# A change to a kernel

A Trainium2 kernel in Tile for eight cores. Each change is traced through the code before it is run; then its result is given, and at the end why.

## The inputs

From the reference program:

~~~python
kernel_name = 'mk_adj_preln_d4_adj_r2_9d6167'
~~~

The reference program's inputs, by name, type and shape, before any split over the cores:

~~~text
x: bfloat16 [4096, 128]
adj: bfloat16 [4096, 4096]
L0_gnn_t: bfloat16 [1]
L0_gnn_alpha: bfloat16 [1]
L0_gnn_W: bfloat16 [128, 128]
L0_gnn_b: bfloat16 [128]
L1_gnn_ff0_w: bfloat16 [2, 128, 128]
L1_gnn_ff1_w: bfloat16 [2, 128, 128]
L1_gnn_attn_w: bfloat16 [2, 256]
L1_gnn_g1: bfloat16 [128]
L1_gnn_b1: bfloat16 [128]
L1_gnn_g2: bfloat16 [128]
L1_gnn_b2: bfloat16 [128]
L2_gnn_cmt_weight: bfloat16 [4096]
L2_gnn_W: bfloat16 [128, 128]
L2_gnn_a: bfloat16 [256]
~~~

## The kernel

This version passes the check below.

~~~python
from concourse import mybir
import concourse.bass as bass
BF = mybir.dt.bfloat16
F32 = mybir.dt.float32
ALU = mybir.AluOpType
ACT = mybir.ActivationFunctionType
GROUPS = [list(range(8))]
PW = 132
BIG = 1e30
SYNC = mybir.DependencyInfo(mybir.DependencyClass.Sync, mybir.DependencyReason.DATA)
def input_shard_spec():
    return {"x": (("core_a", "core_b", "hbm"), None)}
def kernel(tc, ins, outs):
    nc = tc.nc
    V, S, G, T = nc.vector, nc.scalar, nc.gpsimd, nc.tensor
    adj, x = ins["adj"], ins["x"]
    with tc.sbuf_pool(name="sb", bufs=1) as sb, tc.sbuf_pool(name="wk", bufs=2) as wk, \
            tc.psum_pool(name="pacc", bufs=1) as pacc, tc.psum_pool(name="pm", bufs=4) as pm:
        def bank(dt=F32, n=512):
            return pm.tile([128, n], dt, name="bank")
        def acc4():
            return pacc.tile([128, 4, 512], F32, name="acc4")
        x_own = sb.tile([128, 4, 128], BF, name="x_own")
        nc.scalar.dma_start(out=x_own[:], in_=x[:, :].rearrange("(p q) f -> p q f", q=4))
        w0 = sb.tile([128, 128], BF, name="w0")
        nc.scalar.dma_start(out=w0[:], in_=ins["L0_gnn_W"][:, :])
        al = sb.tile([128, 1], BF, name="al")
        nc.sync.dma_start(out=al[:], in_=ins["L0_gnn_alpha"][:].unsqueeze(0).broadcast_to((128, 1)))
        bb = sb.tile([128, 128], BF, name="bb")
        nc.scalar.dma_start(out=bb[:], in_=ins["L0_gnn_b"][:].unsqueeze(0).broadcast_to((128, 128)))
        pid = nc.sync.partition_id()
        arow = adj[bass.ds(pid * 512, 512), :].rearrange("(p q) c -> p q c", q=4)
        ccol = adj[:, bass.ds(pid * 512, 512)].rearrange("(r p q) c -> r p q c", r=8, q=4)
        A = []
        for c in range(8):
            t = sb.tile([128, 4, 512], BF, name=f"A{c}", tag=f"A{c}")
            nc.sync.dma_start(out=t[:], in_=arow[:, :, c * 512:(c + 1) * 512])
            A.append(t)
        ident = sb.tile([128, 128], BF, name="ident")
        V.memset(ident[:], 0.0)
        G.affine_select(out=ident[:], in_=ident[:], pattern=[[-1, 128]], compare_op=ALU.not_equal, fill=1.0, base=0, channel_multiplier=1)
        cst = sb.tile([128, 4], F32, name="cst")
        V.memset(cst[:, 0:1], 1e-5)
        V.memset(cst[:, 1:2], 1e-10)
        V.memset(cst[:, 2:3], -1.0)
        eps, eps2, m1 = cst[:, 0:1], cst[:, 1:2], cst[:, 2:3]
        def load_small(ap, shape, name):
            t = sb.tile(shape, BF, name=name)
            nc.gpsimd.dma_start(out=t[:], in_=ap)
            return t
        ff0 = load_small(ins["L1_gnn_ff0_w"][:, :, :].rearrange("k o f -> o k f"), [128, 2, 128], "ff0")
        ff1 = load_small(ins["L1_gnn_ff1_w"][:, :, :].rearrange("k o f -> o k f"), [128, 2, 128], "ff1")
        w2 = load_small(ins["L2_gnn_W"][:, :], [128, 128], "w2")
        aw = sb.tile([128, 2, 2], BF, name="aw")
        a2 = sb.tile([128, 2], BF, name="a2")
        gb = sb.tile([128, 4], BF, name="gb")
        with nc.allow_non_contiguous_dma(reason="tiny vectors"):
            nc.gpsimd.dma_start(out=aw[:], in_=ins["L1_gnn_attn_w"][:, :].rearrange("k (s c) -> c k s", s=2))
            nc.gpsimd.dma_start(out=a2[:], in_=ins["L2_gnn_a"][:].rearrange("(s c) -> c s", s=2))
            for i, n in enumerate(["g1", "b1", "g2", "b2"]):
                nc.gpsimd.dma_start(out=gb[:, i:i + 1], in_=ins["L1_gnn_" + n][:].unsqueeze(1))
        def bc(t):
            return t.unsqueeze(2).broadcast_to((128, 4, 128))
        def stats(src, mv, q):
            st = wk.tile([128, 6], F32, name="st", bufs=4)
            V.bn_stats(st[:], src)
            V.bn_aggr(mv[:, q, :], st[:])
        def exchange(evs, emit):
            with tc.collective(replica_groups=GROUPS, shared_outs=[e[:] for e in evs], sems=len(evs)) as cc:
                incs = [cc.remote_dma_broadcast_einops(e[:], emit(i), remote_sem=cc.sems[i], repeat="R p f -> S p R f") for i, e in enumerate(evs)]
                for i, e in enumerate(evs):
                    cc.wait_inc(cc.sems[i], incs[i], acquire=[e[:]])
        def evset(name, w=PW, n=4):
            return [sb.tile([128, 8, w], BF, name=f"{name}{i}", tag=f"ev{w}_{i}", bufs=2 if w == PW else 1) for i in range(n)]
        def rsqrt(mvv, name, bias):
            sd = wk.tile([128, 4], F32, name="sd")
            S.activation(out=sd[:], in_=mvv, func=ACT.Sqrt, bias=bias, scale=1.0)
            rs = sb.tile([128, 4], F32, name=name)
            V.reciprocal(rs[:], sd[:])
            return rs
        p = bank(BF, 128)
        T.transpose(p[:], w0[:], ident[:])
        w0T = sb.tile([128, 128], BF, name="w0T")
        S.copy(w0T[:], p[:])
        al2 = sb.tile([128, 2], F32, name="al2")
        V.tensor_copy(al2[:, 0:1], al[:])
        V.tensor_scalar(out=al2[:, 1:2], in0=al2[:, 0:1], scalar1=-1.0, scalar2=1.0, op0=ALU.mult, op1=ALU.add)
        ab = sb.tile([128, 2, 128], F32, name="ab")
        V.tensor_scalar(out=ab[:, 0, :], in0=bb[:], scalar1=al2[:, 0:1], scalar2=None, op0=ALU.mult)
        al1e = sb.tile([128, 1], F32, name="al1e")
        V.tensor_scalar(out=al1e[:], in0=al2[:, 1:2], scalar1=1e-30, scalar2=None, op0=ALU.add)
        V.tensor_scalar(out=ab[:, 1, :], in0=bb[:], scalar1=al1e[:], scalar2=None, op0=ALU.mult)
        mv0 = sb.tile([128, 4, 2], F32, name="mv0")
        g0 = sb.tile([128, 4, 128], BF, name="g0")
        for q in range(4):
            stats(x_own[:, q, :], mv0, q)
            V.tensor_scalar(out=g0[:, q, :], in0=x_own[:, q, :], scalar1=mv0[:, q, 0:1], scalar2=0.0, op0=ALU.subtract, op1=ALU.max)
        rs0 = rsqrt(mv0[:, :, 1], "rs0", eps)
        ra = sb.tile([128, 2, 4], F32, name="ra")
        V.tensor_scalar(out=ra[:, 0, :], in0=rs0[:], scalar1=al2[:, 0:1], scalar2=None, op0=ALU.mult)
        V.tensor_scalar(out=ra[:, 1, :], in0=rs0[:], scalar1=al2[:, 1:2], scalar2=None, op0=ALU.mult)
        pay0 = sb.tile([128, 4, PW], BF, name="pay0")
        own0 = sb.tile([128, 4, PW], BF, name="own0")
        V.tensor_copy(pay0[:, :, 128:129], al2[:, 0:1].unsqueeze(1).broadcast_to((128, 4, 1)))
        V.tensor_copy(own0[:, :, 128:129], al1e[:].unsqueeze(1).broadcast_to((128, 4, 1)))
        V.memset(pay0[:, :, 129:132], 0.0)
        ev0 = evset("ev0")
        pt = bank(BF, 512)
        pv0 = bank()
        for q in range(4):
            T.transpose(pt[:, q * 128:(q + 1) * 128], g0[:, q, :], ident[:])
        gT0 = sb.tile([128, 512], BF, name="gT0")
        V.tensor_copy(gT0[:, 0:256], pt[:, 0:256])
        S.copy(gT0[:, 256:512], pt[:, 256:512])
        for q in range(4):
            T.matmul(pv0[:, q * 128:(q + 1) * 128], gT0[:, q * 128:(q + 1) * 128], w0T[:], start=True, stop=True)
        def emit0(q):
            V.scalar_tensor_tensor(out=pay0[:, q, 0:128], in0=pv0[:, q * 128:(q + 1) * 128], scalar=ra[:, 0, q:q + 1], in1=ab[:, 0, :], op0=ALU.mult, op1=ALU.add)
            return pay0[:, q, :]
        exchange(ev0, emit0)
        for q in range(4):
            V.scalar_tensor_tensor(out=own0[:, q, 0:128], in0=pv0[:, q * 128:(q + 1) * 128], scalar=ra[:, 1, q:q + 1], in1=ab[:, 1, :], op0=ALU.mult, op1=ALU.add)
        adjT = sb.tile([128, 32, 512], BF, name="adjT", tag="adjT")
        maskT = sb.tile([128, 32, 512], BF, name="maskT")
        Av = [t[:].rearrange("i q (p s) -> i q s p", s=4) for t in A]
        o0 = acc4()
        def l0_mm(r, qs, ss, first, stop):
            for q in qs:
                for s in ss:
                    T.matmul(o0[:, q, 0:129], adjT[:, s * 8 + r, q * 128:(q + 1) * 128], ev0[s][:, r, 0:129], start=False, stop=stop and s == 3)
        def l0_tr(r):
            for s in range(4):
                pb = bank(BF, 512)
                for q in range(4):
                    T.transpose(pb[:, q * 128:(q + 1) * 128], Av[r][:, q, s, :], ident[:])
                if s % 2 == 0:
                    V.tensor_copy(adjT[:, s * 8 + r, :], pb[:])
                else:
                    S.copy(adjT[:, s * 8 + r, :], pb[:])
        LAG = 2
        for r in range(8):
            l0_tr(r)
            if r == LAG:
                for q in range(4):
                    T.matmul(o0[:, q, 0:129], ident[:], own0[:, q, 0:129], start=True, stop=False)
            if r >= LAG:
                l0_mm(r - LAG, range(4), range(4), False, False)
        for r in range(8 - LAG, 8):
            l0_mm(r, range(4), range(4), False, r == 7)
        C = []
        for r in range(8):
            t = sb.tile([128, 4, 512], BF, name=f"C{r}", tag=f"A{r}")
            nc.sync.dma_start(out=t[:], in_=ccol[r])
            C.append(t)
        def tr(in_, name):
            p = bank(BF, 128)
            T.transpose(p[:], in_, ident[:])
            t = sb.tile([128, 128], BF, name=name)
            S.copy(t[:], p[:])
            return t
        g32 = sb.tile([128, 4], F32, name="g32")
        V.tensor_copy(g32[:], gb[:])
        Lg = sb.tile([128, 128], BF, name="Lg")
        Lc = sb.tile([128, 128], BF, name="Lc")
        tmpw = wk.tile([128, 128], F32, name="tmpw", bufs=1)
        V.tensor_sub(tmpw[:], ident[:], ident[:, 127:128].broadcast_to((128, 128)))
        V.tensor_scalar(out=Lg[:], in0=tmpw[:], scalar1=g32[:, 0:1], scalar2=None, op0=ALU.mult)
        V.tensor_copy(Lg[:, 127:128], gb[:, 1:2])
        V.tensor_scalar(out=tmpw[:], in0=ident[:], scalar1=-1.0 / 128, scalar2=None, op0=ALU.add)
        V.tensor_scalar(out=Lc[:], in0=tmpw[:], scalar1=g32[:, 0:1], scalar2=None, op0=ALU.mult)
        C2 = sb.tile([128, 128], BF, name="C2")
        V.tensor_copy(C2[:], tmpw[:])
        b1rep = sb.tile([128, 128], BF, name="b1rep")
        V.tensor_copy(b1rep[:], gb[:, 1:2].broadcast_to((128, 128)))
        b2rep = sb.tile([128, 128], BF, name="b2rep")
        V.tensor_copy(b2rep[:], gb[:, 3:4].broadcast_to((128, 128)))
        Wp, ff1c, br1 = [], [], []
        wc = sb.tile([128, 4], BF, name="wc")
        gbias = sb.tile([128, 2], F32, name="gbias")
        for k in range(2):
            R = sb.tile([128, 130], BF, name=f"R{k}")
            p = bank(BF, 128)
            T.transpose(p[:], ff0[:, k, :], ident[:])
            S.copy(R[:, 0:128], p[:])
            p = bank(F32, 2)
            T.matmul(p[:], ff0[:, k, :], aw[:, k, :], start=True, stop=True)
            V.tensor_copy(R[:, 128:130], p[:])
            p = bank(F32, 128)
            T.matmul(p[:], Lg[:], R[:, 0:128], start=True, stop=True)
            W = sb.tile([128, 129], BF, name=f"Wp{k}")
            S.copy(W[:, 0:128], p[:])
            V.tensor_copy(W[:, 128:129], ident[:, 127:128])
            Wp.append(W)
            p = bank(F32, 4)
            T.matmul(p[:, 0:2], Lc[:], R[:, 128:130], start=True, stop=True)
            V.tensor_copy(wc[:, k:4:2], p[:, 1::-1] if False else p[:, 0:2])
            p = bank(F32, 4)
            T.matmul(p[:, 0:2], b1rep[:], R[:, 128:130], start=True, stop=True)
            cs2 = wk.tile([128, 2], F32, name="cs2")
            V.tensor_copy(cs2[:], p[:, 0:2])
            V.tensor_tensor(out=gbias[:, k:k + 1], in0=cs2[:, 0:1], in1=cs2[:, 1:2], op=ALU.add)
            fT = tr(ff1[:, k, :], f"ff1T{k}")
            fg = wk.tile([128, 128], BF, name="fg")
            V.tensor_scalar(out=fg[:], in0=fT[:], scalar1=g32[:, 2:3], scalar2=None, op0=ALU.mult)
            p = bank(F32, 128)
            T.matmul(p[:], C2[:], fg[:], start=True, stop=True)
            fc = sb.tile([128, 128], BF, name=f"ff1c{k}")
            S.copy(fc[:], p[:])
            ff1c.append(fc)
            p = bank(F32, 128)
            T.matmul(p[:], b2rep[:], fT[:], start=True, stop=True)
            br = sb.tile([128, 128], F32, name=f"br{k}")
            V.tensor_scalar(out=br[:], in0=p[:], scalar1=1.0, scalar2=None, op0=ALU.add)
            br1.append(br)
        V.tensor_scalar(out=gbias[:], in0=gbias[:], scalar1=-0.99, scalar2=None, op0=ALU.mult)
        w2T = tr(w2[:], "w2T")
        W2 = sb.tile([128, 130], BF, name="W2")
        V.tensor_copy(W2[:, 0:128], w2[:])
        p = bank(F32, 2)
        T.matmul(p[:], w2T[:], a2[:], start=True, stop=True)
        V.tensor_copy(W2[:, 128:130], p[:])
        for s in range(4):
            V.tensor_scalar(out=maskT[:, s * 8:s * 8 + 8, :], in0=adjT[:, s * 8:s * 8 + 8, :], scalar1=0.0, scalar2=None, op0=ALU.is_gt)
        vpid = nc.vector.partition_id()
        msave = sb.tile([128, 4, 512], BF, name="msave")
        eye4 = wk.tile([128, 4, 512], BF, name="eye4", bufs=1)
        V.memset(eye4[:], 0.0)
        for q in range(4):
            V.tensor_copy(eye4[:, q, q * 128:(q + 1) * 128], ident[:])
        mview = maskT[:].rearrange("p (s r) i -> p s r i", s=4)
        mown = mview[:, :, bass.ds(vpid, 1), :]
        V.tensor_copy(msave[:].unsqueeze(2), mown)
        V.tensor_tensor(out=mown, in0=msave[:].unsqueeze(2), in1=eye4[:].unsqueeze(2), op=ALU.max)
        dinv = sb.tile([128, 4], F32, name="dinv")
        x1 = sb.tile([128, 4, 128], F32, name="x1")
        mv1 = sb.tile([128, 4, 2], F32, name="mv1")
        mv1g = sb.tile([128, 4, 2], F32, name="mv1g")
        g1 = sb.tile([128, 4, 128], BF, name="g1")
        gT1 = sb.tile([128, 512], BF, name="gT1")
        pt = bank(BF, 512)
        pd = bank(F32, 16)
        V.reciprocal(dinv[:], o0[:, :, 128])
        for q in range(4):
            t2 = wk.tile([128, 128], F32, name="t2")
            S.activation(out=t2[:], in_=o0[:, q, 0:128], func=ACT.Relu, scale=dinv[:, q:q + 1])
            V.tensor_tensor(out=x1[:, q, :], in0=t2[:], in1=x_own[:, q, :], op=ALU.add)
            stats(x1[:, q, :], mv1, q)
            V.tensor_scalar(out=g1[:, q, :], in0=x1[:, q, :], scalar1=mv1[:, q, 0:1], scalar2=0.0, op0=ALU.subtract, op1=ALU.max)
            T.transpose(pt[:, q * 128:(q + 1) * 128], g1[:, q, :], ident[:])
            S.copy(gT1[:, q * 128:(q + 1) * 128], pt[:, q * 128:(q + 1) * 128])
            T.matmul(pd[:, 4 * q:4 * q + 4], gT1[:, q * 128:(q + 1) * 128], wc[:], start=True, stop=True)
            stats(g1[:, q, :], mv1g, q)
        wv = wk.tile([128, 4], F32, name="wv")
        V.scalar_tensor_tensor(out=wv[:], in0=mv1[:, :, 1], scalar=1e-5, in1=mv1g[:, :, 1], op0=ALU.mult, op1=ALU.add)
        r2 = rsqrt(wv[:], "r2", eps2)
        ds = sb.tile([128, 4, 4], F32, name="ds")
        V.tensor_tensor(out=ds[:], in0=pd[:].rearrange("p (q n) -> p q n", n=4), in1=r2[:].unsqueeze(2).broadcast_to((128, 4, 4)), op=ALU.mult)
        pay1 = [sb.tile([128, 4, PW], BF, name=f"pay1_{k}") for k in range(2)]
        Fp = sb.tile([128, 4, 2], F32, name="Fp")
        S.activation(out=Fp[:], in_=ds[:, :, 2:4], func=ACT.Exp, scale=0.01)
        rF = sb.tile([128, 4, 2], F32, name="rF")
        V.tensor_tensor(out=rF[:], in0=Fp[:], in1=r2[:].unsqueeze(2).broadcast_to((128, 4, 2)), op=ALU.mult)
        for k in range(2):
            G.memset(pay1[k][:, :, 129:132], 0.0)
            S.activation(out=pay1[k][:, :, 127:128], in_=Fp[:, :, k:k + 1], func=ACT.Copy)
            S.activation(out=pay1[k][:, :, 128:129], in_=ds[:, :, 2 + k:3 + k], func=ACT.Exp, scale=0.99)
        ev1 = [evset("ev1a"), evset("ev1b")]
        Gc = sb.tile([128, 2, 4], BF, name="Gc")
        for k in range(2):
            S.activation(out=Gc[:, k, :], in_=ds[:, :, k], func=ACT.Exp, scale=-0.99, bias=gbias[:, k:k + 1])
        def emit1(i):
            k, q = i // 4, i % 4
            V.tensor_scalar(out=pay1[k][:, q, 0:127], in0=g1[:, q, 0:127], scalar1=mv1g[:, q, 0:1], scalar2=rF[:, q, k:k + 1], op0=ALU.subtract, op1=ALU.mult)
            return pay1[k][:, q, :]
        exchange(ev1[0] + ev1[1], emit1)
        Gk = []
        for k in range(2):
            ps = bank()
            for q in range(4):
                T.matmul(ps[:, q * 128:(q + 1) * 128], Gc[:, k, q:q + 1].broadcast_to((128, 128)), ident[:], start=True, stop=True)
            g = sb.tile([128, 512], BF, name=f"G{k}")
            S.copy(g[:], ps[:])
            Gk.append(g)
        rs1 = rsqrt(mv1[:, :, 1], "rs1", eps)
        h1 = sb.tile([128, 4, 128], BF, name="h1")
        x1m = sb.tile([128, 4, 128], F32, name="x1m")
        for q in range(4):
            G.tensor_scalar(out=h1[:, q, :], in0=g1[:, q, :], scalar1=rs1[:, q:q + 1], scalar2=1.0, op0=ALU.mult, op1=ALU.mult)
        G.tensor_scalar(out=x1m[:], in0=x1[:], scalar1=1.0, scalar2=-1.0, op0=ALU.mult, op1=ALU.add)
        RELU, POOL, DVE = "relu", "pool", "dve"
        def produce(kind, g, ev, col, s, h):
            n = produce.n % 8
            produce.n += 1
            Tt = Pt = TP[:, 4 * n:4 * n + 4, :]
            for j in range(4):
                c = ev[s][:, 4 * h + j, col:col + 1]
                if kind == RELU:
                    S.activation(out=Tt[:, j, :], in_=g[:], func=ACT.Relu, scale=-1.0, bias=c)
                else:
                    V.tensor_scalar(out=Tt[:, j, :], in0=g[:], scalar1=c, scalar2=None, op0=ALU.max)
            (G if kind == POOL else V).tensor_tensor(out=Pt, in0=Tt, in1=maskT[:, s * 8 + 4 * h:s * 8 + 4 * h + 4, :], op=ALU.mult)
            return Pt
        produce.n = 0
        TP = sb.tile([128, 32, 512], BF, name="TP", tag="adjT")
        KINDS = [POOL, RELU, DVE, RELU, POOL, RELU, DVE, DVE]
        ORDER = [1, 2, 3, 0, 5, 6, 7, 4]
        o1 = acc4()
        xacc = x1m
        mv2 = sb.tile([128, 4, 2], F32, name="mv2")
        g2 = sb.tile([128, 4, 128], BF, name="g2")
        for k in range(2):
            ev = ev1[k]
            Ps = {}
            relus = [i for i in range(8) if KINDS[i] == RELU]
            for n, i in enumerate(relus):
                for j in range(4):
                    t = (i // 2) * 8 + 4 * (i % 2) + j
                    T.matmul(o1[:, 2 + k, :], ev[i // 2][:, 4 * (i % 2) + j, 0:128], maskT[:, t, :], start=n == 0 and j == 0, stop=n == len(relus) - 1 and j == 3)
            for i in range(8):
                Ps[i] = produce(KINDS[i], Gk[k], ev, 128, i // 2, i % 2)
            for n, i in enumerate(ORDER):
                for j in range(4):
                    T.matmul(o1[:, k, :], ev[i // 2][:, 4 * (i % 2) + j, 0:128], Ps[i][:, j, :], start=n == 0 and j == 0, stop=n == 7 and j == 3)
            GM = wk.tile([128, 512], F32, name="GM", bufs=1)
            V.tensor_tensor(out=GM[:], in0=o1[:, 2 + k, :], in1=Gk[k][:], op=ALU.mult)
            ob = wk.tile([128, 512], BF, name="ob")
            pp = [bank(F32, 258) for _ in range(2)]
            mva = sb.tile([128, 4, 2], F32, name=f"mva{k}")
            rz = wk.tile([128, 4], F32, name="rz")
            att = wk.tile([128, 4, 128], BF, name="att")
            pt = bank(BF, 512)
            aT = wk.tile([128, 512], BF, name="aT")
            pf = bank()
            for q in range(4):
                sl = slice(q * 128, (q + 1) * 128)
                V.tensor_tensor(out=ob[:, sl], in0=o1[:, k, sl], in1=GM[:, sl], op=ALU.add)
                pq = pp[q // 2][:, (q % 2) * 129:(q % 2) * 129 + 129]
                T.matmul(pq, ob[:, sl], Wp[k][:], start=True, stop=True)
                V.reciprocal(rz[:, q:q + 1], pq[:, 128:129])
                V.scalar_tensor_tensor(out=att[:, q, :], in0=pq[:, 0:128], scalar=rz[:, q:q + 1], in1=h1[:, q, :], op0=ALU.mult, op1=ALU.add)
                T.transpose(pt[:, sl], att[:, q, :], ident[:])
                S.copy(aT[:, sl], pt[:, sl])
                T.matmul(pf[:, sl], aT[:, sl], ff1c[k][:], start=True, stop=True)
                stats(att[:, q, :], mva, q)
            ra1 = rsqrt(mva[:, :, 1], f"ra1_{k}", eps)
            xn = sb.tile([128, 4, 128], F32, name=f"xn{k}")
            for q in range(4):
                sl = slice(q * 128, (q + 1) * 128)
                yy = wk.tile([128, 128], F32, name="yy")
                V.scalar_tensor_tensor(out=yy[:], in0=pf[:, sl], scalar=ra1[:, q:q + 1], in1=br1[k][:], op0=ALU.mult, op1=ALU.add)
                e = wk.tile([128, 128], F32, name="e")
                S.activation(out=e[:], in_=yy[:], func=ACT.Exp, bias=m1, scale=1.0)
                E = wk.tile([128, 128], F32, name="E")
                V.scalar_tensor_tensor(out=E[:], in0=e[:], scalar=1.0, in1=yy[:], op0=ALU.min, op1=ALU.max)
                V.scalar_tensor_tensor(out=xn[:, q, :], in0=E[:], scalar=0.5, in1=xacc[:, q, :], op0=ALU.mult, op1=ALU.add)
            xacc = xn
        x2 = xacc
        V.tensor_copy(mown, msave[:].unsqueeze(2))
        pt = bank(BF, 512)
        gT2 = sb.tile([128, 512], BF, name="gT2")
        pv = [bank(F32, 260) for _ in range(2)]
        for q in range(4):
            sl = slice(q * 128, (q + 1) * 128)
            stats(x2[:, q, :], mv2, q)
            V.tensor_scalar(out=g2[:, q, :], in0=x2[:, q, :], scalar1=mv2[:, q, 0:1], scalar2=0.0, op0=ALU.subtract, op1=ALU.max)
            T.transpose(pt[:, sl], g2[:, q, :], ident[:])
            S.copy(gT2[:, sl], pt[:, sl])
            T.matmul(pv[q // 2][:, (q % 2) * 130:(q % 2) * 130 + 130], gT2[:, sl], W2[:], start=True, stop=True)
        rs2 = rsqrt(mv2[:, :, 1], "rs2", eps)
        ds2 = sb.tile([128, 4, 2], F32, name="ds2")
        for hq in range(2):
            V.tensor_tensor(out=ds2[:, 2 * hq:2 * hq + 2, :], in0=pv[hq][:].rearrange("p (q n) -> p q n", n=130)[:, :, 128:130],
                            in1=rs2[:, 2 * hq:2 * hq + 2].unsqueeze(2).broadcast_to((128, 2, 2)), op=ALU.mult)
        pay2 = sb.tile([128, 4, PW], BF, name="pay2")
        G.memset(pay2[:, :, 130:132], 0.0)
        Fp2 = sb.tile([128, 4], F32, name="Fp2")
        S.activation(out=Fp2[:], in_=ds2[:, :, 1], func=ACT.Exp, scale=0.2)
        rF2 = sb.tile([128, 4], F32, name="rF2")
        V.tensor_tensor(out=rF2[:], in0=Fp2[:], in1=rs2[:], op=ALU.mult)
        S.activation(out=pay2[:, :, 128:129], in_=Fp2[:].unsqueeze(2), func=ACT.Copy)
        S.activation(out=pay2[:, :, 129:130], in_=ds2[:, :, 1:2], func=ACT.Exp, scale=0.8)
        Gc2 = sb.tile([128, 4], BF, name="Gc2")
        Gc2f = sb.tile([128, 4], F32, name="Gc2f")
        S.activation(out=Gc2f[:], in_=ds2[:, :, 0], func=ACT.Exp, scale=-0.8)
        V.tensor_copy(Gc2[:], Gc2f[:])
        V.tensor_copy(Gc2f[:], Gc2[:])
        ev2 = evset("ev2")
        def emit2(q):
            V.tensor_scalar(out=pay2[:, q, 0:128], in0=pv[q // 2][:, (q % 2) * 130:(q % 2) * 130 + 128], scalar1=rF2[:, q:q + 1], scalar2=None, op0=ALU.mult)
            return pay2[:, q, :]
        exchange(ev2, emit2)
        ps = bank()
        for q in range(4):
            T.matmul(ps[:, q * 128:(q + 1) * 128], Gc2[:, q:q + 1].broadcast_to((128, 128)), ident[:], start=True, stop=True)
        G2 = sb.tile([128, 512], BF, name="G2")
        S.copy(G2[:], ps[:])
        o2 = acc4()
        relus = [i for i in range(8) if KINDS[i] == RELU]
        KINDS2 = KINDS
        seq = []
        for n, i in enumerate(relus):
            for j in range(4):
                seq.append(("M", i, j))
        Ps = {}
        for i in range(8):
            Ps[i] = produce(KINDS2[i], G2, ev2, 129, i // 2, i % 2)
        for i in ORDER:
            for j in range(4):
                seq.append(("P", i, j))
        for n, (kind, i, j) in enumerate(seq):
            t = (i // 2) * 8 + 4 * (i % 2) + j
            for q in range(4):
                if kind == "M":
                    lhs, o = maskT[:, t, q * 128:(q + 1) * 128], 256
                else:
                    lhs, o = Ps[i][:, j, q * 128:(q + 1) * 128], 0
                T.matmul(o2[:, q, o:o + 129], lhs, ev2[i // 2][:, 4 * (i % 2) + j, 0:129], start=n == 0, stop=n == len(seq) - 1, skip_group_check=True)
        x3 = sb.tile([128, 4, 128], F32, name="x3")
        mv3 = sb.tile([128, 4, 2], F32, name="mv3")
        g3 = sb.tile([128, 4, 128], BF, name="g3")
        for q in range(4):
            GM2 = wk.tile([128, 129], F32, name="GM2")
            S.activation(out=GM2[:], in_=o2[:, q, 256:385], func=ACT.Copy, scale=Gc2f[:, q:q + 1])
            oo = wk.tile([128, 129], F32, name="oo")
            V.tensor_tensor(out=oo[:], in0=o2[:, q, 0:129], in1=GM2[:], op=ALU.add)
            rz2 = wk.tile([128, 1], F32, name="rz2")
            V.reciprocal(rz2[:], oo[:, 128:129])
            rl = wk.tile([128, 128], F32, name="rl")
            V.tensor_scalar(out=rl[:], in0=oo[:, 0:128], scalar1=rz2[:], scalar2=0.0, op0=ALU.mult, op1=ALU.max)
            V.tensor_tensor(out=x3[:, q, :], in0=rl[:], in1=x2[:, q, :], op=ALU.add)
            stats(x3[:, q, :], mv3, q)
            V.tensor_scalar(out=g3[:, q, :], in0=x3[:, q, :], scalar1=mv3[:, q, 0:1], scalar2=0.0, op0=ALU.subtract, op1=ALU.max)
        rs3 = rsqrt(mv3[:, :, 1], "rs3", eps)
        pay3 = sb.tile([128, 4, PW], BF, name="pay3")
        G.memset(pay3[:], 1.0)
        ev3 = evset("ev3")
        def emit3(q):
            V.tensor_scalar(out=pay3[:, q, 0:128], in0=g3[:, q, :], scalar1=rs3[:, q:q + 1], scalar2=None, op0=ALU.mult)
            return pay3[:, q, :]
        exchange(ev3, emit3)
        o3 = acc4()
        Cv = [t[:].rearrange("p s (c q) -> p s q c", q=4) for t in C]
        def l3_mm(s, q):
            for r in range(8):
                T.matmul(o3[:, q, 0:129], Cv[r][:, s, q, :], ev3[s][:, r, 0:129], start=s == 0 and r == 0, stop=s == 3 and r == 7)
        for s in range(2):
            for q in range(4):
                l3_mm(s, q)
        for q in range(4):
            l3_mm(2, q)
            l3_mm(3, q)
        pay4 = sb.tile([128, 4, 128], BF, name="pay4")
        ev4 = evset("ev4", 128, 4)
        oview = outs[0].rearrange("(r p q) f -> q p r f", r=8, q=4)
        def emit4(q):
            z = wk.tile([128, 1], F32, name="z", bufs=4)
            V.tensor_scalar(out=z[:], in0=o3[:, q, 128:129], scalar1=0.0, scalar2=None, op0=ALU.is_equal)
            d = wk.tile([128, 1], F32, name="d", bufs=4)
            V.tensor_tensor(out=d[:], in0=o3[:, q, 128:129], in1=z[:], op=ALU.add)
            V.reciprocal(d[:], d[:])
            ci = wk.tile([128, 1], F32, name="ci", bufs=4)
            V.tensor_tensor(out=ci[:], in0=d[:], in1=z[:], op=ALU.subtract)
            V.scalar_tensor_tensor(out=pay4[:, q, :], in0=o3[:, q, 0:128], scalar=ci[:], in1=x3[:, q, :], op0=ALU.mult, op1=ALU.add)
            return pay4[:, q, :]
        exchange(ev4, emit4)
        for q in range(4):
            (nc.sync if q % 2 == 0 else nc.scalar).dma_start(out=oview[q], in_=ev4[q][:])
~~~

## The check

Each version is built for the chip and then run in the instruction-level simulator with its race detector on. The run must end, and the outputs must be finite and agree with the reference within bounds. A version can fail by a data race, a semaphore race, a deadlock, NaN or inf, wrong values, a read of memory that it has not written, or a refusal by the build. The simulator fills memory that was never written with NaN and refuses most reads of bytes that still belong to an earlier tile. Tile gives a tile its slot at its first write; tiles of one tag take their slots in the order in which the code first writes them, while other ready work may be reordered; a deadlock over slots is found when the kernel is built. The race detector takes semaphore waits and drains, with what follows from them, as order. Queue order serves between TensorE's matmuls and transposes, except in the row-tile case below; on another engine it does not order a compute instruction's write after an earlier compute instruction's read, whatever the distance. It also counts as data races, when nothing orders them, two engines on one PSUM bank and 32-partition quadrant, reads included; two matmuls from different row tiles of one tiling mode into one bank and quadrant; and two Pool instructions in which different Q7 cores both read or both write the same 16 partitions, the cores being counted from each operand's start partition. A wait on an engine's compute instruction covers its earlier compute instructions. Most reads of SBUF or PSUM bytes last written under another tensor's name are refused, padding included.

## Change 1, to the kernel above

~~~diff
--- before.py
+++ after.py
@@ -1,3 +1,4 @@
+import math
 from concourse import mybir
 import concourse.bass as bass
 BF = mybir.dt.bfloat16
@@ -6,7 +7,7 @@
 ACT = mybir.ActivationFunctionType
 GROUPS = [list(range(8))]
 PW = 132
-BIG = 1e30
+NA = 4
 SYNC = mybir.DependencyInfo(mybir.DependencyClass.Sync, mybir.DependencyReason.DATA)
 def input_shard_spec():
     return {"x": (("core_a", "core_b", "hbm"), None)}
@@ -31,19 +32,21 @@
         pid = nc.sync.partition_id()
         arow = adj[bass.ds(pid * 512, 512), :].rearrange("(p q) c -> p q c", q=4)
         ccol = adj[:, bass.ds(pid * 512, 512)].rearrange("(r p q) c -> r p q c", r=8, q=4)
-        A = []
+        A, a_dma = [], []
         for c in range(8):
             t = sb.tile([128, 4, 512], BF, name=f"A{c}", tag=f"A{c}")
-            nc.sync.dma_start(out=t[:], in_=arow[:, :, c * 512:(c + 1) * 512])
+            a_dma.append(nc.sync.dma_start(out=t[:], in_=arow[:, :, c * 512:(c + 1) * 512]))
             A.append(t)
         ident = sb.tile([128, 128], BF, name="ident")
         V.memset(ident[:], 0.0)
         G.affine_select(out=ident[:], in_=ident[:], pattern=[[-1, 128]], compare_op=ALU.not_equal, fill=1.0, base=0, channel_multiplier=1)
-        cst = sb.tile([128, 4], F32, name="cst")
+        cst = sb.tile([128, 5], F32, name="cst")
         V.memset(cst[:, 0:1], 1e-5)
         V.memset(cst[:, 1:2], 1e-10)
         V.memset(cst[:, 2:3], -1.0)
-        eps, eps2, m1 = cst[:, 0:1], cst[:, 1:2], cst[:, 2:3]
+        V.memset(cst[:, 3:4], 4e-5)
+        V.memset(cst[:, 4:5], -1.0 - math.log(2.0))
+        eps, eps2, m1, eps4, melu = (cst[:, i:i + 1] for i in range(5))
         def load_small(ap, shape, name):
             t = sb.tile(shape, BF, name=name)
             nc.gpsimd.dma_start(out=t[:], in_=ap)
@@ -72,9 +75,9 @@
                     cc.wait_inc(cc.sems[i], incs[i], acquire=[e[:]])
         def evset(name, w=PW, n=4):
             return [sb.tile([128, 8, w], BF, name=f"{name}{i}", tag=f"ev{w}_{i}", bufs=2 if w == PW else 1) for i in range(n)]
-        def rsqrt(mvv, name, bias):
+        def rsqrt(mvv, name, bias, scale=1.0):
             sd = wk.tile([128, 4], F32, name="sd")
-            S.activation(out=sd[:], in_=mvv, func=ACT.Sqrt, bias=bias, scale=1.0)
+            S.activation(out=sd[:], in_=mvv, func=ACT.Sqrt, bias=bias, scale=scale)
             rs = sb.tile([128, 4], F32, name=name)
             V.reciprocal(rs[:], sd[:])
             return rs
@@ -115,7 +118,10 @@
         for q in range(4):
             T.matmul(pv0[:, q * 128:(q + 1) * 128], gT0[:, q * 128:(q + 1) * 128], w0T[:], start=True, stop=True)
         def emit0(q):
-            V.scalar_tensor_tensor(out=pay0[:, q, 0:128], in0=pv0[:, q * 128:(q + 1) * 128], scalar=ra[:, 0, q:q + 1], in1=ab[:, 0, :], op0=ALU.mult, op1=ALU.add)
+            last = V.scalar_tensor_tensor(out=pay0[:, q, 0:128], in0=pv0[:, q * 128:(q + 1) * 128], scalar=ra[:, 0, q:q + 1], in1=ab[:, 0, :], op0=ALU.mult, op1=ALU.add)
+            if q == 3:
+                for c in range(NA, 8):
+                    tc.add_manual_dep(a_dma[c].ins, last.ins.name, SYNC, reason="broadcast first")
             return pay0[:, q, :]
         exchange(ev0, emit0)
         for q in range(4):
@@ -124,34 +130,21 @@
         maskT = sb.tile([128, 32, 512], BF, name="maskT")
         Av = [t[:].rearrange("i q (p s) -> i q s p", s=4) for t in A]
         o0 = acc4()
-        def l0_mm(r, qs, ss, first, stop):
-            for q in qs:
-                for s in ss:
-                    T.matmul(o0[:, q, 0:129], adjT[:, s * 8 + r, q * 128:(q + 1) * 128], ev0[s][:, r, 0:129], start=False, stop=stop and s == 3)
+        def l0_mm(r):
+            for q in range(4):
+                for s in range(4):
+                    T.matmul(o0[:, q, 0:129], adjT[:, s * 8 + r, q * 128:(q + 1) * 128], ev0[s][:, r, 0:129], start=False, stop=r == 7 and s == 3)
         def l0_tr(r):
-            for s in range(4):
-                pb = bank(BF, 512)
-                for q in range(4):
-                    T.transpose(pb[:, q * 128:(q + 1) * 128], Av[r][:, q, s, :], ident[:])
-                if s % 2 == 0:
-                    V.tensor_copy(adjT[:, s * 8 + r, :], pb[:])
+            for h in range(2):
+                pb = bank(BF, 1024)
+                for j in range(2):
+                    for q in range(4):
+                        T.transpose(pb[:, j * 512 + q * 128:j * 512 + (q + 1) * 128], Av[r][:, q, 2 * h + j, :], ident[:])
+                dst = adjT[:].rearrange("p (s r) i -> p r s i", r=8)[:, r, 2 * h:2 * h + 2, :]
+                if (2 * r + h) % 5 in (1, 3):
+                    S.copy(dst, pb[:].rearrange("p (s i) -> p s i", s=2))
                 else:
-                    S.copy(adjT[:, s * 8 + r, :], pb[:])
-        LAG = 2
-        for r in range(8):
-            l0_tr(r)
-            if r == LAG:
-                for q in range(4):
-                    T.matmul(o0[:, q, 0:129], ident[:], own0[:, q, 0:129], start=True, stop=False)
-            if r >= LAG:
-                l0_mm(r - LAG, range(4), range(4), False, False)
-        for r in range(8 - LAG, 8):
-            l0_mm(r, range(4), range(4), False, r == 7)
-        C = []
-        for r in range(8):
-            t = sb.tile([128, 4, 512], BF, name=f"C{r}", tag=f"A{r}")
-            nc.sync.dma_start(out=t[:], in_=ccol[r])
-            C.append(t)
+                    V.tensor_copy(dst, pb[:].rearrange("p (s i) -> p s i", s=2))
         def tr(in_, name):
             p = bank(BF, 128)
             T.transpose(p[:], in_, ident[:])
@@ -177,7 +170,7 @@
         Wp, ff1c, br1 = [], [], []
         wc = sb.tile([128, 4], BF, name="wc")
         gbias = sb.tile([128, 2], F32, name="gbias")
-        for k in range(2):
+        def weights_k(k):
             R = sb.tile([128, 130], BF, name=f"R{k}")
             p = bank(BF, 128)
             T.transpose(p[:], ff0[:, k, :], ident[:])
@@ -210,17 +203,43 @@
             p = bank(F32, 128)
             T.matmul(p[:], b2rep[:], fT[:], start=True, stop=True)
             br = sb.tile([128, 128], F32, name=f"br{k}")
-            V.tensor_scalar(out=br[:], in0=p[:], scalar1=1.0, scalar2=None, op0=ALU.add)
+            V.tensor_scalar(out=br[:], in0=p[:], scalar1=1.0, scalar2=0.5, op0=ALU.add, op1=ALU.mult)
             br1.append(br)
-        V.tensor_scalar(out=gbias[:], in0=gbias[:], scalar1=-0.99, scalar2=None, op0=ALU.mult)
-        w2T = tr(w2[:], "w2T")
-        W2 = sb.tile([128, 130], BF, name="W2")
-        V.tensor_copy(W2[:, 0:128], w2[:])
-        p = bank(F32, 2)
-        T.matmul(p[:], w2T[:], a2[:], start=True, stop=True)
-        V.tensor_copy(W2[:, 128:130], p[:])
+        def weights_post():
+            V.tensor_scalar(out=gbias[:], in0=gbias[:], scalar1=0.99, scalar2=None, op0=ALU.mult)
+            w2T = tr(w2[:], "w2T")
+            W2 = sb.tile([128, 130], BF, name="W2")
+            V.tensor_copy(W2[:, 0:128], w2[:])
+            p = bank(F32, 2)
+            T.matmul(p[:], w2T[:], a2[:], start=True, stop=True)
+            V.tensor_copy(W2[:, 128:130], p[:])
+            return W2
+        for r in range(5):
+            l0_tr(r)
+        for q in range(4):
+            T.matmul(o0[:, q, 0:129], ident[:], own0[:, q, 0:129], start=True, stop=False)
+        l0_mm(0)
+        l0_mm(1)
+        l0_tr(5)
+        l0_mm(2)
+        l0_mm(3)
+        weights_k(0)
+        l0_tr(6)
+        l0_mm(4)
+        weights_k(1)
+        l0_tr(7)
+        W2 = weights_post()
+        for r in range(5, 8):
+            l0_mm(r)
+        C = []
+        for r in range(8):
+            t = sb.tile([128, 4, 512], BF, name=f"C{r}", tag=f"A{r}")
+            nc.sync.dma_start(out=t[:], in_=ccol[r])
+            C.append(t)
         for s in range(4):
-            V.tensor_scalar(out=maskT[:, s * 8:s * 8 + 8, :], in0=adjT[:, s * 8:s * 8 + 8, :], scalar1=0.0, scalar2=None, op0=ALU.is_gt)
+            for h in range(2):
+                sl = slice(s * 8 + 4 * h, s * 8 + 4 * h + 4)
+                (V if s < 3 else G).tensor_scalar(out=maskT[:, sl, :], in0=adjT[:, sl, :], scalar1=0.0, scalar2=1.0, op0=ALU.is_gt, op1=ALU.mult)
         vpid = nc.vector.partition_id()
         msave = sb.tile([128, 4, 512], BF, name="msave")
         eye4 = wk.tile([128, 4, 512], BF, name="eye4", bufs=1)
@@ -261,13 +280,13 @@
         rF = sb.tile([128, 4, 2], F32, name="rF")
         V.tensor_tensor(out=rF[:], in0=Fp[:], in1=r2[:].unsqueeze(2).broadcast_to((128, 4, 2)), op=ALU.mult)
         for k in range(2):
-            G.memset(pay1[k][:, :, 129:132], 0.0)
+            G.memset(pay1[k][:, :, 128:130], 0.0)
             S.activation(out=pay1[k][:, :, 127:128], in_=Fp[:, :, k:k + 1], func=ACT.Copy)
-            S.activation(out=pay1[k][:, :, 128:129], in_=ds[:, :, 2 + k:3 + k], func=ACT.Exp, scale=0.99)
+            S.activation(out=pay1[k][:, :, 130:132].bitcast(F32), in_=ds[:, :, 2 + k:3 + k], func=ACT.Exp, scale=0.99)
         ev1 = [evset("ev1a"), evset("ev1b")]
         Gc = sb.tile([128, 2, 4], BF, name="Gc")
         for k in range(2):
-            S.activation(out=Gc[:, k, :], in_=ds[:, :, k], func=ACT.Exp, scale=-0.99, bias=gbias[:, k:k + 1])
+            S.activation(out=Gc[:, k, :], in_=ds[:, :, k], func=ACT.Exp, scale=0.99, bias=gbias[:, k:k + 1])
         def emit1(i):
             k, q = i // 4, i % 4
             V.tensor_scalar(out=pay1[k][:, q, 0:127], in0=g1[:, q, 0:127], scalar1=mv1g[:, q, 0:1], scalar2=rF[:, q, k:k + 1], op0=ALU.subtract, op1=ALU.mult)
@@ -288,41 +307,51 @@
             G.tensor_scalar(out=h1[:, q, :], in0=g1[:, q, :], scalar1=rs1[:, q:q + 1], scalar2=1.0, op0=ALU.mult, op1=ALU.mult)
         G.tensor_scalar(out=x1m[:], in0=x1[:], scalar1=1.0, scalar2=-1.0, op0=ALU.mult, op1=ALU.add)
         RELU, POOL, DVE = "relu", "pool", "dve"
-        def produce(kind, g, ev, col, s, h):
-            n = produce.n % 8
-            produce.n += 1
-            Tt = Pt = TP[:, 4 * n:4 * n + 4, :]
-            for j in range(4):
-                c = ev[s][:, 4 * h + j, col:col + 1]
-                if kind == RELU:
-                    S.activation(out=Tt[:, j, :], in_=g[:], func=ACT.Relu, scale=-1.0, bias=c)
-                else:
-                    V.tensor_scalar(out=Tt[:, j, :], in0=g[:], scalar1=c, scalar2=None, op0=ALU.max)
-            (G if kind == POOL else V).tensor_tensor(out=Pt, in0=Tt, in1=maskT[:, s * 8 + 4 * h:s * 8 + 4 * h + 4, :], op=ALU.mult)
-            return Pt
-        produce.n = 0
-        TP = sb.tile([128, 32, 512], BF, name="TP", tag="adjT")
-        KINDS = [POOL, RELU, DVE, RELU, POOL, RELU, DVE, DVE]
-        ORDER = [1, 2, 3, 0, 5, 6, 7, 4]
+        KINDS = [RELU, POOL, DVE, RELU, POOL, RELU, DVE, DVE]
+        ORDER = [0, 2, 3, 1, 5, 6, 7, 4]
+        TPa = sb.tile([128, 32, 512], BF, name="TPa", tag="adjT")
+        TPb = sb.tile([128, 16, 512], BF, name="TPb")
+        slots = [TPa[:, 4 * i:4 * i + 4, :] for i in range(8)] + [TPb[:, 4 * i:4 * i + 4, :] for i in range(4)]
+        used = [0]
+        def group_mask(i):
+            return maskT[:, i * 4:i * 4 + 4, :]
+        def head_slots(H):
+            out = {}
+            for i in range(8):
+                out[i] = slots[used[0] % 12]
+                used[0] += 1
+            for i in range(8):
+                if KINDS[i] == RELU:
+                    V.tensor_tensor(out=out[i], in0=H[:].unsqueeze(1).broadcast_to((128, 4, 512)), in1=group_mask(i), op=ALU.mult)
+            return out
+        def produce(H, ev, sl):
+            for i in range(8):
+                s, h = i // 2, i % 2
+                for j in range(4):
+                    c = ev[s][:, 4 * h + j, 130:132].bitcast(F32)
+                    if KINDS[i] == RELU:
+                        S.activation(out=sl[i][:, j, :], in_=sl[i][:, j, :], func=ACT.Relu, scale=c, bias=m1)
+                    else:
+                        V.tensor_scalar(out=sl[i][:, j, :], in0=H[:], scalar1=c, scalar2=1.0, op0=ALU.mult, op1=ALU.max)
+                if KINDS[i] != RELU:
+                    (G if KINDS[i] == POOL else V).tensor_tensor(out=sl[i], in0=sl[i], in1=group_mask(i), op=ALU.mult)
+        def steps():
+            out = [("M", i, j) for i in range(8) if KINDS[i] == RELU for j in range(4)]
+            return out + [("P", i, j) for i in ORDER for j in range(4)]
         o1 = acc4()
         xacc = x1m
         mv2 = sb.tile([128, 4, 2], F32, name="mv2")
         g2 = sb.tile([128, 4, 128], BF, name="g2")
+        sl1 = [head_slots(Gk[k]) if k == 0 else None for k in range(2)]
         for k in range(2):
             ev = ev1[k]
-            Ps = {}
-            relus = [i for i in range(8) if KINDS[i] == RELU]
-            for n, i in enumerate(relus):
-                for j in range(4):
-                    t = (i // 2) * 8 + 4 * (i % 2) + j
-                    T.matmul(o1[:, 2 + k, :], ev[i // 2][:, 4 * (i % 2) + j, 0:128], maskT[:, t, :], start=n == 0 and j == 0, stop=n == len(relus) - 1 and j == 3)
-            for i in range(8):
-                Ps[i] = produce(KINDS[i], Gk[k], ev, 128, i // 2, i % 2)
-            for n, i in enumerate(ORDER):
-                for j in range(4):
-                    T.matmul(o1[:, k, :], ev[i // 2][:, 4 * (i % 2) + j, 0:128], Ps[i][:, j, :], start=n == 0 and j == 0, stop=n == 7 and j == 3)
-            GM = wk.tile([128, 512], F32, name="GM", bufs=1)
-            V.tensor_tensor(out=GM[:], in0=o1[:, 2 + k, :], in1=Gk[k][:], op=ALU.mult)
+            if k == 1:
+                sl1[1] = head_slots(Gk[1])
+            produce(Gk[k], ev, sl1[k])
+            seq = steps()
+            for n, (kind, i, j) in enumerate(seq):
+                rhs = maskT[:, 4 * i + j, :] if kind == "M" else sl1[k][i][:, j, :]
+                T.matmul(o1[:, k, :], ev[i // 2][:, 4 * (i % 2) + j, 0:128], rhs, start=n == 0, stop=n == len(seq) - 1)
             ob = wk.tile([128, 512], BF, name="ob")
             pp = [bank(F32, 258) for _ in range(2)]
             mva = sb.tile([128, 4, 2], F32, name=f"mva{k}")
@@ -333,7 +362,7 @@
             pf = bank()
             for q in range(4):
                 sl = slice(q * 128, (q + 1) * 128)
-                V.tensor_tensor(out=ob[:, sl], in0=o1[:, k, sl], in1=GM[:, sl], op=ALU.add)
+                S.copy(ob[:, sl], o1[:, k, sl])
                 pq = pp[q // 2][:, (q % 2) * 129:(q % 2) * 129 + 129]
                 T.matmul(pq, ob[:, sl], Wp[k][:], start=True, stop=True)
                 V.reciprocal(rz[:, q:q + 1], pq[:, 128:129])
@@ -342,17 +371,16 @@
                 S.copy(aT[:, sl], pt[:, sl])
                 T.matmul(pf[:, sl], aT[:, sl], ff1c[k][:], start=True, stop=True)
                 stats(att[:, q, :], mva, q)
-            ra1 = rsqrt(mva[:, :, 1], f"ra1_{k}", eps)
+            ra1 = rsqrt(mva[:, :, 1], f"ra1_{k}", eps4, 4.0)
             xn = sb.tile([128, 4, 128], F32, name=f"xn{k}")
             for q in range(4):
                 sl = slice(q * 128, (q + 1) * 128)
-                yy = wk.tile([128, 128], F32, name="yy")
+                yy = wk.tile([128, 128], F32, name="yy", bufs=4)
                 V.scalar_tensor_tensor(out=yy[:], in0=pf[:, sl], scalar=ra1[:, q:q + 1], in1=br1[k][:], op0=ALU.mult, op1=ALU.add)
-                e = wk.tile([128, 128], F32, name="e")
-                S.activation(out=e[:], in_=yy[:], func=ACT.Exp, bias=m1, scale=1.0)
-                E = wk.tile([128, 128], F32, name="E")
-                V.scalar_tensor_tensor(out=E[:], in0=e[:], scalar=1.0, in1=yy[:], op0=ALU.min, op1=ALU.max)
-                V.scalar_tensor_tensor(out=xn[:, q, :], in0=E[:], scalar=0.5, in1=xacc[:, q, :], op0=ALU.mult, op1=ALU.add)
+                e = wk.tile([128, 128], F32, name="e", bufs=4)
+                S.activation(out=e[:], in_=yy[:], func=ACT.Exp, bias=melu, scale=2.0)
+                V.scalar_tensor_tensor(out=yy[:], in0=e[:], scalar=0.5, in1=yy[:], op0=ALU.min, op1=ALU.max)
+                (G if k == 0 else V).tensor_tensor(out=xn[:, q, :], in0=yy[:], in1=xacc[:, q, :], op=ALU.add)
             xacc = xn
         x2 = xacc
         V.tensor_copy(mown, msave[:].unsqueeze(2))
@@ -372,18 +400,15 @@
             V.tensor_tensor(out=ds2[:, 2 * hq:2 * hq + 2, :], in0=pv[hq][:].rearrange("p (q n) -> p q n", n=130)[:, :, 128:130],
                             in1=rs2[:, 2 * hq:2 * hq + 2].unsqueeze(2).broadcast_to((128, 2, 2)), op=ALU.mult)
         pay2 = sb.tile([128, 4, PW], BF, name="pay2")
-        G.memset(pay2[:, :, 130:132], 0.0)
+        G.memset(pay2[:, :, 129:130], 0.0)
         Fp2 = sb.tile([128, 4], F32, name="Fp2")
         S.activation(out=Fp2[:], in_=ds2[:, :, 1], func=ACT.Exp, scale=0.2)
         rF2 = sb.tile([128, 4], F32, name="rF2")
         V.tensor_tensor(out=rF2[:], in0=Fp2[:], in1=rs2[:], op=ALU.mult)
         S.activation(out=pay2[:, :, 128:129], in_=Fp2[:].unsqueeze(2), func=ACT.Copy)
-        S.activation(out=pay2[:, :, 129:130], in_=ds2[:, :, 1:2], func=ACT.Exp, scale=0.8)
+        S.activation(out=pay2[:, :, 130:132].bitcast(F32), in_=ds2[:, :, 1:2], func=ACT.Exp, scale=0.8)
         Gc2 = sb.tile([128, 4], BF, name="Gc2")
-        Gc2f = sb.tile([128, 4], F32, name="Gc2f")
-        S.activation(out=Gc2f[:], in_=ds2[:, :, 0], func=ACT.Exp, scale=-0.8)
-        V.tensor_copy(Gc2[:], Gc2f[:])
-        V.tensor_copy(Gc2f[:], Gc2[:])
+        S.activation(out=Gc2[:], in_=ds2[:, :, 0], func=ACT.Exp, scale=0.8)
         ev2 = evset("ev2")
         def emit2(q):
             V.tensor_scalar(out=pay2[:, q, 0:128], in0=pv[q // 2][:, (q % 2) * 130:(q % 2) * 130 + 128], scalar1=rF2[:, q:q + 1], scalar2=None, op0=ALU.mult)
@@ -395,34 +420,18 @@
         G2 = sb.tile([128, 512], BF, name="G2")
         S.copy(G2[:], ps[:])
         o2 = acc4()
-        relus = [i for i in range(8) if KINDS[i] == RELU]
-        KINDS2 = KINDS
-        seq = []
-        for n, i in enumerate(relus):
-            for j in range(4):
-                seq.append(("M", i, j))
-        Ps = {}
-        for i in range(8):
-            Ps[i] = produce(KINDS2[i], G2, ev2, 129, i // 2, i % 2)
-        for i in ORDER:
-            for j in range(4):
-                seq.append(("P", i, j))
+        sl2 = head_slots(G2)
+        produce(G2, ev2, sl2)
+        seq = steps()
         for n, (kind, i, j) in enumerate(seq):
-            t = (i // 2) * 8 + 4 * (i % 2) + j
-            for q in range(4):
-                if kind == "M":
-                    lhs, o = maskT[:, t, q * 128:(q + 1) * 128], 256
-                else:
-                    lhs, o = Ps[i][:, j, q * 128:(q + 1) * 128], 0
-                T.matmul(o2[:, q, o:o + 129], lhs, ev2[i // 2][:, 4 * (i % 2) + j, 0:129], start=n == 0, stop=n == len(seq) - 1, skip_group_check=True)
+            for q in range(4):
+                lhs = (maskT[:, 4 * i + j, :] if kind == "M" else sl2[i][:, j, :])[:, q * 128:(q + 1) * 128]
+                T.matmul(o2[:, q, 0:129], lhs, ev2[i // 2][:, 4 * (i % 2) + j, 0:129], start=n == 0, stop=n == len(seq) - 1)
         x3 = sb.tile([128, 4, 128], F32, name="x3")
         mv3 = sb.tile([128, 4, 2], F32, name="mv3")
         g3 = sb.tile([128, 4, 128], BF, name="g3")
         for q in range(4):
-            GM2 = wk.tile([128, 129], F32, name="GM2")
-            S.activation(out=GM2[:], in_=o2[:, q, 256:385], func=ACT.Copy, scale=Gc2f[:, q:q + 1])
-            oo = wk.tile([128, 129], F32, name="oo")
-            V.tensor_tensor(out=oo[:], in0=o2[:, q, 0:129], in1=GM2[:], op=ALU.add)
+            oo = o2[:, q, :]
             rz2 = wk.tile([128, 1], F32, name="rz2")
             V.reciprocal(rz2[:], oo[:, 128:129])
             rl = wk.tile([128, 128], F32, name="rl")
~~~

### Trace

1. Hunks in order.
 - Imports: `math` added, `BIG` dropped (no printed use), `NA = 4` added.
 - A loads: handles are kept in `a_dma`.
 - `cst` grows to five columns.
 - `rsqrt` gains `scale`.
 - `emit0` adds manual dependencies for A4..A7.
 - `l0_mm`/`l0_tr`: two strips per bank, copies split between ScalarE and VectorE.
 - The weight code becomes functions and is interleaved with layer 0; the C loads move after it.
 - `br` is halved and the `gbias` sign flips.
 - Masks: s = 3 moves to Pool.
 - `pay1`/`pay2` carry an fp32 value in columns 130:132.
 - `Gc`/`Gc2` signs flip.
 - `produce` is rewritten with 12 slots in TPa and TPb.
 - `o1`/`o2` use one bank per group.
 - The ELU is folded by a half, and its final add for k = 0 goes to Pool.

2. Constants. The generator `(cst[:, i:i + 1] for i in range(5))` unpacks into five names, and the memsets cover columns 0 to 4. Column 3 is 4e-5 and column 4 is -1 - ln 2. Every column is written before its first use.

3. Does `tc.add_manual_dep(a_dma[c].ins, last.ins.name, SYNC, ...)` make a cycle? It runs at q = 3 for c = 4..7. `last` reads pv0, ra and ab, which come from x_own, w0, bb and al. The al load sits before the A loads on sync, and x_own, w0 and bb are on scalar. None of them needs A4..A7. If the loads wait for `last`, the first consumer is `l0_tr(4)`, traced after `exchange(ev0, emit0)`. If the edge points the other way, `last` waits for plain loads. Both directions are acyclic. How the builder treats an edge into the collective block is not printed.

4. Layer 0 transposes. `bank(BF, 1024)` is 2048 bytes, one bank; the last slice is 512 + 384 to 1024. The destination is adjT viewed as `p r s i`, with s in 2h..2h+1 at index s*8+r. For r = 0, h = 0 this is tiles 0 and 8; for r = 7, h = 1 it is 23 and 31. These are the indices `l0_mm` reads. Runs are even in length and aligned, so the Trainium skill's pairing rule for 2-byte transposes places each element at its own address.

5. Accumulation in o0. The ident matmul with `start=True` comes after tr(0..4) and before `l0_mm(0)`. Then r runs 0,1,2,3,4,5,6,7, each after its own transposes, and the stop is at r = 7, s = 3. Each q has its own bank of acc4, so no `first_mm` clears another group; the pb and weight banks are separate tiles.

6. Could banks of `pm` deadlock through the interleaving? `weights_k` takes p tiles one at a time, each copied out at once. pv0 is held until emit0 and own0 finish, and neither needs a later bank. The four slots suffice. In the k loop pp takes 2, pt 1 and pf 1, four as before. No cycle appears.

7. Names. `weights_k` uses Lg, Lc, C2, b1rep, b2rep and g32, all written above the calls. `W2` is returned by `weights_post()`, which runs after both k, so gbias is complete when scaled. C takes tag A{r} after all transposes are traced.

8. Space. Large tiles: A 32768, adjT/TPa 32768, maskT 32768, TPb 16384, ev132 16896, ev128 8192, msave and eye4 8192, together 147968. Other sb tiles come to about 38 KB and wk to about 13 KB, plus a few KB of small tiles. The sum is near 203000 bytes against about 212,800. It fits with around 10 KB left.

9. Masks. Pool reads adjT and writes maskT 24..31, both in SBUF, and `is_gt` then `mult 1.0` gives 0 or 1. `mown` on VectorE spans a dynamic r over every s, so it overlaps Pool's writes; the access history of Tile orders it. TPa's first write comes after adjT's readers through the slot release.

10. Is the bitcast legal? Row stride is 264 bytes and column 130 is at byte 260, both multiples of 4, in pay1 and in ev. The shape [128,4,2] in bf16 becomes [128,4,1] in fp32, matching `ds[:, :, 2+k:3+k]`. Are all 132 columns written before the broadcast? pay1: 0:127 by emit1, 127 by ScalarE, 128:130 by Pool, 130:132 by ScalarE. pay2: 0:128, 128, 129, 130:132. Both are full. The matmuls read 0:128 or 0:129, so raw halves never enter the PE. The DMA has bf16 on both sides and does not cast.

11. Attention algebra. Formerly max(G, c)·mask with G = exp(-0.99d + b). Now H = 1/G, and max(cH, 1)·mask is the same divided by G. The factor depends only on the destination and cancels in the normalisation by row 127 (through Wp column 128) or column 128. The RELU form is relu(c·H·mask − 1): for mask 1 it gives max(cH,1) − 1, for mask 0 it gives relu(−1) = 0, and the "M" steps add mask·1. `gbias` is now +0.99 with scale +0.99, consistent. In layer 2 exp(0.8 d) takes the same role on both sides.

12. Slots. Head one takes 0..7, head two 8..11 and 0..3, head three 4..11. `head_slots` prewrites indices 0, 3 and 5, the RELU ones; the others are written by `produce` before their multiply. Each write follows the earlier matmuls in the trace, so Tile sees the write after read. `group_mask(i)` is tiles 4i..4i+3, equal to s*8+4h. ORDER lists all eight.

13. PSUM groups. o1[:, k, :] is one group of 12 + 32 matmuls, with start only at n = 0. Banks 2 and 3 are neither written nor read now. o2[:, q, 0:129] has one group per bank. ob is copied from one PSUM source; `oo` is a PSUM view, and reciprocal and tensor_scalar take one PSUM tensor with an SBUF pointer scalar. All legal.

14. ELU. ra1 = 1/sqrt(4v + 4eps) is half the old value, br is half, so yy is half. exp(2yy − 1 − ln 2) is half the old e, and min with 0.5 then max with yy gives half of E. `xn = yy + xacc` matches. Pool's add reads yy and x1m and writes xn in SBUF on all 128 partitions, so the cores keep their own partitions.

15. Forecast. No fault was followed to a failure. The riskiest new access is the fp32 scalar read from ev columns 130:132, closed by the ScalarE write to `pay1[k][:, :, 130:132].bitcast(F32)` and the 4-byte aligned 264-byte row. The remaining doubt is the manual edge into the collective block. A pass is expected.

Verdict before the run: it passes the check (chance of passing: 80 in 100).

### Result

The version produced NaN or inf.

~~~text
concourse.bass_interp.WorkerFailure: Worker process crashed during simulation: 4 (exit code 1), 5 (exit code 1), 6 (exit code 1)
Worker 4 raised bass_rust.NonfiniteError: pay1_0_731 has 1 nan elements, 0.005918560606060606%
(The other workers' errors are in this exception's `raised`, and on stderr.)
~~~

## Trying a fix

Worker 4 reports one NaN in `pay1_0_731`, 0.0059185606 %, which is 1 of 16896 = 128 × 132: one `pay1[0][:, q, :]`, the slice `emit1` hands to the broadcast. The errors of workers 5 and 6 are not printed. A bad `Fp` or `rF` would spoil columns 0 to 127 of a row, not one element. The line with `pay1[k][:, :, 130:132].bitcast(F32)` stores an fp32 Exp; the bf16 send reads its low 16 bits, arbitrary mantissa bits, as element 130. Where they are 0x7F81 to 0x7FFF, or the same with the sign set, that element is a NaN although the fp32 value is finite. The repair here keeps both halves finite and the fp32 scalar read. Writing the rounded value to column 131 over a zero column 130 does both. `pay2` has the same slip.

~~~diff
--- before.py
+++ after.py
@@ -281,7 +281,7 @@
         V.tensor_tensor(out=rF[:], in0=Fp[:], in1=r2[:].unsqueeze(2).broadcast_to((128, 4, 2)), op=ALU.mult)
         for k in range(2):
-            G.memset(pay1[k][:, :, 128:130], 0.0)
+            G.memset(pay1[k][:, :, 128:131], 0.0)
             S.activation(out=pay1[k][:, :, 127:128], in_=Fp[:, :, k:k + 1], func=ACT.Copy)
-            S.activation(out=pay1[k][:, :, 130:132].bitcast(F32), in_=ds[:, :, 2 + k:3 + k], func=ACT.Exp, scale=0.99)
+            S.activation(out=pay1[k][:, :, 131:132], in_=ds[:, :, 2 + k:3 + k], func=ACT.Exp, scale=0.99)
         ev1 = [evset("ev1a"), evset("ev1b")]
         Gc = sb.tile([128, 2, 4], BF, name="Gc")
@@ -401,5 +401,5 @@
                             in1=rs2[:, 2 * hq:2 * hq + 2].unsqueeze(2).broadcast_to((128, 2, 2)), op=ALU.mult)
         pay2 = sb.tile([128, 4, PW], BF, name="pay2")
-        G.memset(pay2[:, :, 129:130], 0.0)
+        G.memset(pay2[:, :, 129:131], 0.0)
         Fp2 = sb.tile([128, 4], F32, name="Fp2")
         S.activation(out=Fp2[:], in_=ds2[:, :, 1], func=ACT.Exp, scale=0.2)
@@ -407,5 +407,5 @@
         V.tensor_tensor(out=rF2[:], in0=Fp2[:], in1=rs2[:], op=ALU.mult)
         S.activation(out=pay2[:, :, 128:129], in_=Fp2[:].unsqueeze(2), func=ACT.Copy)
-        S.activation(out=pay2[:, :, 130:132].bitcast(F32), in_=ds2[:, :, 1:2], func=ACT.Exp, scale=0.8)
+        S.activation(out=pay2[:, :, 131:132], in_=ds2[:, :, 1:2], func=ACT.Exp, scale=0.8)
         Gc2 = sb.tile([128, 4], BF, name="Gc2")
         S.activation(out=Gc2[:], in_=ds2[:, :, 0], func=ACT.Exp, scale=0.8)
~~~

Every payload column is still written once, and columns 130 and 131 are a bf16 zero and a bf16 Exp, so the send meets no accidental NaN. The consumers' fp32 view of `ev` then reads exactly the bf16 value. The cost is rounding of c, which the passing version had too. No space is added. Later parts of the change, such as the fp32 scale on ScalarE, the shared slots and the Pool add, may hide another fault. Chance of passing: 87 in 100.

The patched version passed the check.

The run shows that the sends of `pay1` and `pay2` now pass, and with them the rest of the kernel; no message had reported `pay2`; the patched version was not run on a chip. The patch cures the fault: the stored bytes themselves change, and no order is added. It gives up the fp32 precision of the exponentials, while the fp32 scalar reads stay. The `pay2` hunks were not tested alone, and no other printed payload packs fp32 into bf16 columns.

## Why change 1 failed

The rule that decides the case is the simulator's finiteness test, seen in the message: it judges a payload at the dtype of the access. A low half of arbitrary bits is a NaN about once in 258, so a slice of 128 of them holds roughly 0.5. Before the change each exponential was rounded to bf16 in one column of its own, so no half of an fp32 number was ever sent.

On a chip the bytes would be copied uncast, the matmuls stop at column 128 or 129, and the only reader bitcasts back to F32, so only the checker objects (not run).

The trace in hindsight. Step 10 went wrong. It visited the exact bytes and closed on "Both are full" and "raw halves never enter the PE. The DMA has bf16 on both sides and does not cast." That covers alignment, coverage and the machine's use of the data. It assumed that bytes carried under a bf16 name need not be finite as bf16.

Printed evidence stood against this: the check lists NaN or inf as a failure of its own, apart from wrong values, `pay1` is declared `BF`, and `emit1` returns the entire 132-column row. Each core sends eight `pay1` slices, so at about one NaN in two slices a failure somewhere on eight cores was nearly certain.

Step 15 named the fp32 read of the same columns in `ev` as the riskiest access, not the bf16 read of the payload; it closed that by the ScalarE write and the alignment, and put the remaining doubt on the manual dependency. That dependency stands unchanged in the patched version, which passed. Recounted, the large-tile sum of 147968 bytes in step 8 and the slot numbers in step 12 are right.

To carry over. When a change packs an fp32 value by bitcast into columns of a bf16 payload, check what each 16-bit half looks like as bf16 wherever the payload is moved under its bf16 name. Alignment, full coverage and an uncast copy do not satisfy a finiteness check.
